# Re-timed attention schedule: three scan steps per slot, and next-stage layer norm and routing pulled into the current stage

A Trainium2 kernel in raw Bass, reviewed for correctness before it was run.

## The reference

~~~python
import numpy as np
import jax
import jax.numpy as jnp
def _softmax(x, axis=-1):
    return jax.nn.softmax(x, axis=axis)
def _gelu(x):
    return jax.nn.gelu(x, approximate=True)
def _silu(x):
    return jax.nn.silu(x)
def _sigmoid(x):
    return jax.nn.sigmoid(x)
def _layernorm(x, axis=-1, eps=1e-05):
    m = jnp.mean(x, axis=axis, keepdims=True)
    v = jnp.var(x, axis=axis, keepdims=True)
    return (x - m) / jnp.sqrt(v + eps)
def _scatter_add(tgt, idx, src, axis=0):
    return tgt.at[idx].add(src)
def _segment_sum(src, seg, n):
    return jax.ops.segment_sum(src, seg, n)
kernel_name = 'mk_macaron_d1_jaxref_r8_d4d0e9'
def setup_inputs(seed: int=0):
    np.random.seed(seed)
    _w = jnp.asarray
    def _L0_attn_setup():
        import jax, jax.numpy as jnp
        import numpy as np
        EPS = 1e-05
        key = jax.random.key(seed)
        ks = jax.random.split(key, 16)
        B, T, D = (8, 256, 128)
        Hh, KD, VD, LR, GLR = (4, 64, 128, 32, 64)
        s = 0.02
        w = lambda k, shape: jax.random.normal(k, shape, jnp.float32) * s
        return {'hidden_states': jax.random.normal(ks[0], (B, T, D), jnp.float32), 'mu_x': w(ks[1], (D,)), 'W_x1': w(ks[2], (5 * LR, D)), 'W_x2': w(ks[3], (D, 5 * LR)), 'x_bias': jnp.zeros((5, D), jnp.float32), 'W_r': w(ks[4], (KD, D)), 'W_k': w(ks[5], (KD, D)), 'W_v': w(ks[6], (VD, D)), 'W_g': w(ks[7], (VD, D)), 'A_w': w(ks[8], (GLR, D)), 'B_w': w(ks[9], (KD, GLR)), 'b_w': jnp.zeros((KD,), jnp.float32), 'bonus': w(ks[10], (Hh, KD // Hh)), 'gn_weight': jnp.ones((VD,), jnp.float32), 'gn_bias': jnp.zeros((VD,), jnp.float32), 'W_o': w(ks[11], (D, VD))}
    _L0_attn_in = _L0_attn_setup()
    def _L0_ffn_setup():
        import jax, jax.numpy as jnp
        import numpy as np
        B, N, C, F, E, K = (2, 256, 128, 512, 8, 2)
        key = jax.random.key(seed)
        k = jax.random.split(key, 6)
        xavier1 = float(np.sqrt(6.0 / (C + F)))
        xavier2 = float(np.sqrt(6.0 / (F + C)))
        return {'x': jax.random.normal(k[0], (B, N, C), dtype=jnp.float32), 'router_w': jax.random.normal(k[1], (E, C), dtype=jnp.float32) * 0.01, 'w1': jax.random.uniform(k[2], (E, F, C), dtype=jnp.float32, minval=-xavier1, maxval=xavier1), 'b1': jnp.zeros((E, F), dtype=jnp.float32), 'w2': jax.random.uniform(k[3], (E, C, F), dtype=jnp.float32, minval=-xavier2, maxval=xavier2), 'b2': jnp.zeros((E, C), dtype=jnp.float32)}
    _L0_ffn_in = _L0_ffn_setup()
    _d = {'L0_attn_hidden_states': _L0_attn_in['hidden_states'], 'L0_attn_mu_x': _L0_attn_in['mu_x'], 'L0_attn_W_x1': _L0_attn_in['W_x1'], 'L0_attn_W_x2': _L0_attn_in['W_x2'], 'L0_attn_x_bias': _L0_attn_in['x_bias'], 'L0_attn_W_r': _L0_attn_in['W_r'], 'L0_attn_W_k': _L0_attn_in['W_k'], 'L0_attn_W_v': _L0_attn_in['W_v'], 'L0_attn_W_g': _L0_attn_in['W_g'], 'L0_attn_A_w': _L0_attn_in['A_w'], 'L0_attn_B_w': _L0_attn_in['B_w'], 'L0_attn_b_w': _L0_attn_in['b_w'], 'L0_attn_bonus': _L0_attn_in['bonus'], 'L0_attn_gn_weight': _L0_attn_in['gn_weight'], 'L0_attn_gn_bias': _L0_attn_in['gn_bias'], 'L0_attn_W_o': _L0_attn_in['W_o'], 'L0_ffn_router_w': _L0_ffn_in['router_w'], 'L0_ffn_w1': _L0_ffn_in['w1'], 'L0_ffn_b1': _L0_ffn_in['b1'], 'L0_ffn_w2': _L0_ffn_in['w2'], 'L0_ffn_b2': _L0_ffn_in['b2']}
    _x0 = _d['L0_attn_hidden_states']
    _d['L0_attn_hidden_states'] = jax.random.normal(jax.random.fold_in(jax.random.key(seed), 1), (2, 1024, 128), dtype=_x0.dtype)
    del _x0
    return _d
def reference(L0_attn_hidden_states, L0_attn_mu_x, L0_attn_W_x1, L0_attn_W_x2, L0_attn_x_bias, L0_attn_W_r, L0_attn_W_k, L0_attn_W_v, L0_attn_W_g, L0_attn_A_w, L0_attn_B_w, L0_attn_b_w, L0_attn_bonus, L0_attn_gn_weight, L0_attn_gn_bias, L0_attn_W_o, L0_ffn_router_w, L0_ffn_w1, L0_ffn_b1, L0_ffn_w2, L0_ffn_b2):
    def _L0_attn_ref(hidden_states, mu_x, W_x1, W_x2, x_bias, W_r, W_k, W_v, W_g, A_w, B_w, b_w, bonus, gn_weight, gn_bias, W_o):
        import jax, jax.numpy as jnp
        import numpy as np
        EPS = 1e-05
        B, T, D = hidden_states.shape
        Hh = bonus.shape[0]
        x = hidden_states
        shifted = jnp.pad(x, ((0, 0), (1, 0), (0, 0)))[:, :T]
        delta = shifted - x
        lr = W_x1.shape[0] // 5
        z = jnp.tanh((x + delta * mu_x) @ W_x1.T).reshape(B, T, 5, lr)
        mus = jnp.einsum('blnr,dnr->blnd', z, W_x2.reshape(D, 5, lr)) + x_bias
        r_mu, w_mu, k_mu, v_mu, g_mu = (mus[:, :, i] for i in range(5))
        r = (x + delta * r_mu) @ W_r.T
        w = jnp.tanh((x + delta * w_mu) @ A_w.T) @ B_w.T + b_w
        k = (x + delta * k_mu) @ W_k.T
        v = (x + delta * v_mu) @ W_v.T
        g = (x + delta * g_mu) @ W_g.T
        K = W_r.shape[0] // Hh
        V = W_v.shape[0] // Hh
        r = r.reshape(B, T, Hh, K)
        k = k.reshape(B, T, Hh, K)
        w = -jnp.exp(w.reshape(B, T, Hh, K))
        v = v.reshape(B, T, Hh, V)
        u = bonus
        def step(S, inp):
            q_t, k_t, v_t, w_t = inp
            kv = k_t[..., :, None] * v_t[..., None, :]
            o_t = jnp.einsum('bhk,bhkv->bhv', q_t, S + u[None, :, :, None] * kv)
            S = jnp.exp(w_t)[..., None] * S + kv
            return (S, o_t)
        S0 = jnp.zeros((B, Hh, K, V), dtype=x.dtype)
        xs = (jnp.swapaxes(r, 0, 1), jnp.swapaxes(k, 0, 1), jnp.swapaxes(v, 0, 1), jnp.swapaxes(w, 0, 1))
        _, o = jax.lax.scan(step, S0, xs)
        o = jnp.swapaxes(o, 0, 1)
        mean = o.mean(-1, keepdims=True)
        var = o.var(-1, keepdims=True)
        o = (o - mean) / jnp.sqrt(var + EPS)
        o = o.reshape(B, T, Hh * V) * gn_weight + gn_bias
        o = o * jax.nn.silu(g)
        return o @ W_o.T
    def _L0_ffn_ref(x, router_w, w1, b1, w2, b2):
        import jax, jax.numpy as jnp
        import numpy as np
        B, N, C, F, E, K = (2, 256, 128, 512, 8, 2)
        Bb, Nn, Cc = x.shape
        x_flat = x.reshape(-1, Cc)
        logits = jnp.einsum('tc,ec->te', x_flat, router_w)
        probs = jax.nn.softmax(logits, axis=-1)
        top_w, top_idx = jax.lax.top_k(probs, K)
        top_w = top_w / (jnp.sum(top_w, axis=-1, keepdims=True) + 1e-09)
        h = jnp.einsum('tc,efc->tef', x_flat, w1) + b1[None]
        h = jax.nn.relu(h)
        y = jnp.einsum('tef,ecf->tec', h, w2) + b2[None]
        sel = jnp.take_along_axis(y, top_idx[:, :, None], axis=1)
        out = jnp.einsum('tkc,tk->tc', sel, top_w)
        return out.reshape(Bb, Nn, Cc)
    x = L0_attn_hidden_states
    x = x + 0.5 * _L0_ffn_ref(_layernorm(x, axis=-1), L0_ffn_router_w, L0_ffn_w1, L0_ffn_b1, L0_ffn_w2, L0_ffn_b2)
    x = x + _L0_attn_ref(_layernorm(x, axis=-1), L0_attn_mu_x, L0_attn_W_x1, L0_attn_W_x2, L0_attn_x_bias, L0_attn_W_r, L0_attn_W_k, L0_attn_W_v, L0_attn_W_g, L0_attn_A_w, L0_attn_B_w, L0_attn_b_w, L0_attn_bonus, L0_attn_gn_weight, L0_attn_gn_bias, L0_attn_W_o)
    x = x + 0.5 * _L0_ffn_ref(_layernorm(x, axis=-1), L0_ffn_router_w, L0_ffn_w1, L0_ffn_b1, L0_ffn_w2, L0_ffn_b2)
    return x
_drawn_inputs = setup_inputs
def setup_inputs(seed=0):
    import zlib
    import numpy as np
    out = dict(_drawn_inputs(seed))
    spreads = {'L0_attn_x_bias': (0.0, 0.379),
     'L0_attn_b_w': (0.0, 0.8),
     'L0_attn_gn_weight': (1.0, 0.6),
     'L0_attn_gn_bias': (0.0, 0.8),
     'L0_ffn_b1': (0.0, 0.1),
     'L0_ffn_b2': (0.0, 0.1)}
    factors = {'L0_attn_mu_x': 8.0,
     'L0_attn_W_x1': 8.0,
     'L0_attn_W_x2': 8.0,
     'L0_attn_A_w': 8.0,
     'L0_attn_B_w': 8.0,
     'L0_attn_bonus': 8.0}
    for name, (base, spread) in spreads.items():
        noise = np.random.default_rng([zlib.crc32(name.encode()), seed]).standard_normal(out[name].shape)
        drawn = base * np.exp(spread * noise) if base else spread * noise
        out[name] = jnp.asarray(drawn.astype(out[name].dtype))
    for name, factor in factors.items():
        out[name] = (out[name] * factor).astype(out[name].dtype)
    return out
~~~

## The kernel before

This version passed the check below.

Parts that the change does not touch are left out, as marked.

~~~python
from contextlib import ExitStack
import concourse.bass as bass
from concourse import mybir
ALU = mybir.AluOpType
ACT = mybir.ActivationFunctionType
AX = mybir.AxisListType
F32 = mybir.dt.float32
F32R = mybir.dt.float32r
P = 128
NB = 2
NT = 512
E, FC = 8, 4
STEPS = NB * E
KD, NH, NV = 16, 4, 32
NG, VG = 2, 16
BH = NB * NH
EPS = 1e-5
STAGES = [(0, None), (1, 0), (0, 1), (1, None)]
LN_FFN = [0, 2, 6, 10]
LN_ATT = [4, 8]
MIX = [(1, 0), (0, 0), (2, 0), (1, 1), (0, 1), (2, 1), (3, 0), (4, 0), (4, 1), (3, 1)]
MIX_AT = {0: (0, 3), 2: (3, 6), 3: (6, 9), 5: (9, 10)}
T_AN, T_Z, T_MUS, T_PR, T_SC, T_PO = 6, 15, 18, 24, 32, 51
H32, HS, QS, SS = 4, 6, 8, 4
C_ID, C_RED, C_CEN, C_AVG, C_BET, C_TIE = 0, 128, 256, 512, 640, 768
C_SEL = C_TIE + 64
C_ALL = C_SEL + VG * P
W_X1, W_X2, W_X2B, W_R, W_K, W_A, W_B = 0, 160, 288, 416, 480, 544, 608
W_V = 672
W_G = W_V + NG * NB * P
W_O = W_G + NG * NB * P
W_RT = W_O + NG * NB * P
W_B1, W_B2 = W_RT + E, W_RT + E + E * FC
W_MU, W_XB = W_B2 + E, W_B2 + E + 1
W_BW, W_U, W_GW, W_GB = W_XB + 5, W_XB + 6, W_XB + 7, W_XB + 7 + NG
W_ALL = W_GB + NG
def program(nc, xT_in, wexp_in, small_in, const_in, out):
    with ExitStack() as ctx:
        def sb(name, shape, dt=F32):
            return ctx.enter_context(nc.sbuf_tensor(name, shape, dt))
        def sem(name):
            return ctx.enter_context(nc.semaphore(name))
# ... lines 43 to 49 left out
        S = pool_a[:, 4 * NT:4 * NT + SS * (NT + 1)].rearrange("p (a n) -> p a n", a=SS)
# ... lines 51 to 53 left out
        const = sb("const", [P, C_SEL])
        sel = sb("sel", [P, VG, P], F32R)
        rwh = sb("rwh", [P, 2, E], F32R)
        mv = sb("mv", [P, 8, 2])
# ... lines 58 to 61 left out
        xnt = sb("xnt", [P, 8, P])
        aw = xnt[:, 0:4, :].rearrange("p a n -> p (a n)")
        quk = xnt[:, 4:8, :].rearrange("p a n -> p (a n)")
        xhi = sb("xhi", [P, NB, NT], F32R)
        xlo = sb("xlo", [P, NB, NT], F32R)
# ... lines 67 to 69 left out
        G = sb("G", [P, 2, NT])
# ... lines 71 to 84 left out
        U = [ctx.enter_context(nc.psum_tensor(f"U{i}", [P, NT], F32)) for i in range(3)]
        Y = [ctx.enter_context(nc.psum_tensor(f"Y{i}", [P, NT], F32)) for i in range(2)]
        R = [ctx.enter_context(nc.psum_tensor(f"R{i}", [P, NT], F32)) for i in range(2)]
        OB = ctx.enter_context(nc.psum_tensor("OB", [P, NT], F32))
        A = R + [OB]
# ... lines 90 to 129 left out
        def _(pe):
# ... lines 131 to 171 left out
            def to_tokens(bank, half, b):
                for t in range(4):
                    last = pe.transpose(A[bank][:, t * P:(t + 1) * P], xT[:, half, b, t * P:(t + 1) * P], ident)
                last.then_inc(ln_src, 1)
            def to_channels(k, bank):
                pe.wait_ge(ln_nrm, k + 1)
                for t in range(4):
                    last = pe.transpose(A[bank][:, t * P:(t + 1) * P], xnt[:, k % 2 * 4 + t, :], ident)
                last.then_inc(ln_T, 1)
            def prep_src(s, b):
# ... lines 182 to 184 left out
                if s >= 2:
                    pe.wait_ge(yo_r, NG * (s - 1))
                    pe.wait_ge(x_att, NB * (s - 1) if b else NB * (s - 2) + 1)
                to_tokens(1 - b, STAGES[s][0], b)
            def logits(s, b):
                pe.wait_ge(xn_hi, 2 * s + b + 1)
                pe.wait_ge(xn_lo, 2 * s + b + 1)
# ... lines 192 to 214 left out
            def mus_of(h, n):
# ... lines 216 to 220 left out
                if i < 4:
                    mm(A[(n + 1) % 3][:, :], w(W_X2, P, slice(32 * i, 32 * i + 32)), z0[32 * i:32 * i + 32, b, :],
                       start=True, stop=True).then_inc(mus, 1)
                else:
# ... lines 225 to 230 left out
            def proj_vbh(h, bank, at, i, g):
                for b in range(NB):
                    last = mm(A[bank][:, :], w(at + (g * NB + b) * P, P), u[:, i, b, :], start=(b == 0), stop=(b == 1))
                last.then_inc(pr, 1)
            def v_spread(h, m):
                g, j = order(m)
                if m >= 2:
                    pe.wait_ge(kv_r, h * NV + m - 1)
                else:
                    pe.wait_ge(sg_r, NG * h + (2 if m == 0 else 1))
# ... lines 241 to 243 left out
                mm(A[m % 2][:, :], sel[:, j, :], vhi[:, g, :], start=False, stop=True).then_inc(vb, 1)
            def reduce(h, n):
                pe.wait_ge(qs_r, h * NV + 4 * n + 4)
                if n == 0:
                    pe.wait_ge(e_r, h + 1)
# ... lines 249 to 262 left out
            def variance(h):
                pe.wait_ge(sq_r, NG * (h + 1))
                for g in range(NG):
                    last = mm(A[2][:, :], const[:, C_AVG:C_AVG + P], xm[:, g, :], start=(g == 0), stop=(g == 1))
                last.then_inc(var_p, 1)
            def out_proj(h):
                pe.wait_ge(yo_r, NG * (h + 1))
                for b in range(NB):
                    for g in range(NG):
                        last = mm(A[2 * (1 - b)][:, :], w(W_O + (g * NB + b) * P, P), o[:, g, :], start=(g == 0), stop=(g == 1))
                    last.then_inc(yp, 1)
            def beside(s, h, t):
                if t == 0 and s > 0:
                    logits(s, 0)
                if t == 1 and s > 0:
                    logits(s, 1)
                if s == 0:
                    if t == 40:
                        prep_src(1, 0)
                    if t == 44:
                        to_channels(LN_FFN[1], 1)
                    if t == 52:
                        prep_src(1, 1)
                    if t == 56:
                        to_channels(LN_FFN[1] + 1, 0)
                if h is None:
                    return
                k = LN_ATT[h]
                if t == T_AN:
                    for b in range(NB):
                        pe.wait_ge(acc, h * STEPS + (b + 1) * E)
                        pe.wait_ge(xn_lo, 2 * s + 2)
                        to_tokens(b, h, b)
                if t == T_AN + 6:
                    pe.wait_ge(gates, 2 * s + 2)
                    to_channels(k, 2)
                    to_channels(k + 1, 0)
                if t == T_Z:
                    z_of(h, 0)
                    z_of(h, 1)
                if t == T_Z + 1:
                    z_of(h, 2)
                if t - T_MUS in MIX_AT:
                    for n in range(*MIX_AT[t - T_MUS]):
                        mus_of(h, n)
                if t == T_PR:
                    pe.wait_ge(mterm, 10 * h + 8)
                    pe.wait_ge(u_r, 10 * h + 4)
# ... lines 311 to 313 left out
                    proj_bk(h, 0, W_R, 0)
                if t == T_PR + 1:
                    pe.wait_ge(mterm, 10 * h + 10)
                    pe.wait_ge(u_r, 10 * h + 6)
                    proj_bk(h, 1, W_K, 2)
                if t == T_PR + 3:
                    pe.wait_ge(aw_r, h + 1)
                    pe.wait_ge(u_r, 10 * h + 10)
                    proj_vbh(h, 2, W_V, 3, 0)
                    pe.wait_ge(quk_r, h + 1)
                    mm(A[1][:, :], const[:, C_BET:C_BET + P], quk[:, :], start=True, stop=True).then_inc(bet, 1)
                if t == T_PR + 4:
                    pe.wait_ge(q_r, h + 1)
                    proj_vbh(h, 0, W_V, 3, 1)
                if t == T_PR + 5:
                    pe.wait_ge(bet_c, h + 1)
                    proj_vbh(h, 1, W_G, 4, 0)
                if t == T_PR + 6:
                    pe.wait_ge(bv_r, NG * h + 1)
                    for b in range(NB):
                        hb = slice(64 * b, 64 * b + 64)
                        last = mm(A[2][hb, :], w(W_B, 64, hb), aw[hb, :], start=True, stop=True)
                    last.then_inc(wb_r, 1)
                    pe.wait_ge(bv_r, NG * h + 2)
                    proj_vbh(h, 0, W_G, 4, 1)
                if T_SC <= t < T_SC + NV // 2:
                    v_spread(h, 2 * (t - T_SC))
                    v_spread(h, 2 * (t - T_SC) + 1)
                if T_SC + 3 <= t < T_SC + 3 + NV // 2 and (t - T_SC - 3) % 2 == 0:
                    reduce(h, (t - T_SC - 3) // 2)
                if t == T_PO:
                    centre(h)
                if t == T_PO + 2:
                    variance(h)
                if t == T_PO + 7:
                    out_proj(h)
                if t == T_PO + 9:
                    for b in range(NB):
                        prep_src(s + 1, b)
            pe.wait_ge(const_l, 16)
            pe.wait_ge(x_in, 16)
            for b in range(NB):
                prep_src(0, b)
            for b in range(NB):
                to_channels(b, 1 - b)
            for b in range(NB):
                logits(0, b)
            for s, (half, h) in enumerate(STAGES):
                for i in range(STEPS):
                    g = s * STEPS + i
                    for f in range(FC):
                        ffn_up(s, i, f)
                        if g > 0:
                            ffn_down(g - 1, f)
                        beside(s, h, 4 * i + f)
                    gates_out(s, i)
                if h is not None:
                    for b in range(NB):
                        to_channels(LN_FFN[s + 1] + b, 1 - b)
            for f in range(FC):
                ffn_down(4 * STEPS - 1, f)
        @block.scalar
        def _(act):
            def split_w(e):
                act.wait_ge(w_in[e % 2], 16 * (e // 2 + 1))
                act.activation(whi[:, e].rearrange("p a f n -> p (a f n)"), wraw[:, e % 2, :], ACT.Copy).then_inc(whi_s, 1)
            def deviation(k):
                act.wait_ge(ln_var, k + 1)
                v = slice(k % 2 * 4, k % 2 * 4 + 4)
                act.activation(std[:, v], mv[:, v, 1], ACT.Sqrt, bias=epsc[:, 0:1]).then_inc(ln_std, 1)
            def ffn_hi(s, b):
                act.wait_ge(ln_T, LN_FFN[s] + b + 1)
                if s >= 1:
                    act.wait_ge(up, ((s - 1) * STEPS + (b + 1) * E) * FC)
                act.activation(xhi[:, b, :], A[1 - b][:, :], ACT.Copy).then_inc(xn_hi, 1)
            def experts_exp(s, b):
                act.wait_ge(lg_sub, 2 * s + b + 1)
                act.activation(rt[:, 1, 0:4].rearrange("p t e -> p (t e)"), rt[:, 0, 0:4].rearrange("p t e -> p (t e)"),
# ... lines 392 to 399 left out
                    act.wait_ge(down, n - HS + 1)
                bias = w(W_B1 + i % E * FC + f, 1)
                src = U[(5 * g + f) % 3][:, :]
                act.activation(h32[:, n % H32, :], src, ACT.Relu, bias=bias)
                act.activation(hhi[:, n % HS, :], src, ACT.Relu, bias=bias).then_inc(h_f, 1)
            def gate_copy(s, i):
                g = s * STEPS + i
                act.wait_ge(g_T, g + 1)
                if g >= 2:
                    act.wait_ge(comb, g - 1)
                act.activation(G[:, g % 2, :], U[(5 * g + FC) % 3][:, :], ACT.Copy).then_inc(g_c, 1)
            def beside(s, h, t):
                if s > 0 and t == 1:
                    experts_exp(s, 0)
                if s > 0 and t == 2:
                    experts_exp(s, 1)
                if s == 0:
                    if t == 41:
                        deviation(LN_FFN[1])
                    if t == 45:
                        ffn_hi(1, 0)
                    if t == 53:
                        deviation(LN_FFN[1] + 1)
                    if t == 63:
                        ffn_hi(1, 1)
                if h is None:
                    return
                k = LN_ATT[h]
                if t == T_AN + 2:
                    deviation(k)
                    deviation(k + 1)
                if t == T_AN + 6:
                    for b in range(NB):
                        act.wait_ge(ln_T, k + b + 1)
                        if h == 1 and b == 0:
                            act.wait_ge(xa_prev, 1)
                        act.activation(xa[:, b, 1:NT + 1], A[(2, 0)[b]][:, :], ACT.Copy).then_inc(xa_rdy, 1)
                if t == T_Z + 1:
                    for b in range(NB):
                        act.wait_ge(z_p, 3 * h + b + 1)
                        act.activation(z0[:, b, :], A[1 + b][:, :], ACT.Tanh).then_inc(z_r, 1)
                if t == T_Z + 2:
                    act.wait_ge(z_p, 3 * h + 3)
                    act.activation(z1, A[0][0:64, :], ACT.Tanh).then_inc(z_r, 1)
                if t == T_PR + 1:
                    act.wait_ge(pr, 7 * h + 1)
                    act.activation(aw, A[2][:, :], ACT.Tanh).then_inc(aw_r, 1)
                    act.wait_ge(pr, 7 * h + 2)
                    act.activation(q[:, :], A[0][:, :], ACT.Copy).then_inc(q_r, 1)
                    act.wait_ge(pr, 7 * h + 3)
                    act.activation(kk[:, :], A[1][:, :], ACT.Copy).then_inc(k_r, 1)
                if T_PR + 4 <= t < T_PR + 6:
                    g = t - T_PR - 4
                    if g == 0:
                        act.wait_ge(bet, h + 1)
                        act.activation(quk, A[1][:, :], ACT.Copy).then_inc(bet_c, 1)
                    act.wait_ge(pr, 7 * h + 4 + g)
                    act.activation(vhi[:, g, :], A[2 - 2 * g][:, :], ACT.Copy).then_inc(vhi_r, 1)
                if t == T_PR + 6:
                    act.wait_ge(pr, 7 * h + 6)
                    act.activation(sg[:, 0, :], A[1][:, :], ACT.Tanh, scale=0.5).then_inc(sg_t, 1)
                if t == T_PR + 7:
                    act.wait_ge(wb_r, h + 1)
                    act.activation(dec[:, :], A[2][:, :], ACT.Exp, bias=w(W_BW, 1)).then_inc(e_r, 1)
                    act.wait_ge(pr, 7 * h + 7)
                    act.activation(sg[:, 1, :], A[0][:, :], ACT.Tanh, scale=0.5).then_inc(sg_t, 1)
                    act.wait_ge(e_r, h + 1)
                    act.activation(dec[:, :], dec[:, :], ACT.Exp, scale=-1.0).then_inc(dec_r, 1)
                if t == T_PO + 1:
                    for g in range(NG):
                        act.wait_ge(cen, NG * h + g + 1)
                        act.activation(xm[:, g, :], A[g][:, :], ACT.Square).then_inc(sq_r, 1)
                if t == T_PO + 3:
                    act.wait_ge(var_p, h + 1)
                    act.activation(quk, A[2][:, :], ACT.Sqrt, bias=epsc[:, 0:1]).then_inc(sd_r, 1)
                if t == T_PO + 11:
                    for b in range(NB):
                        deviation(LN_FFN[s + 1] + b)
            act.wait_ge(setup, 1)
            deviation(0)
            deviation(1)
            split_w(0)
            ffn_hi(0, 0)
            split_w(1)
            ffn_hi(0, 1)
            experts_exp(0, 0)
            experts_exp(0, 1)
            act.wait_ge(small_l, 16)
            for s, (half, h) in enumerate(STAGES):
                for i in range(STEPS):
                    for f in range(FC):
                        relu(s, i, f)
                        beside(s, h, 4 * i + f)
                    gate_copy(s, i)
                    if s == 0 and i + 2 < E:
                        split_w(i + 2)
                if h is not None:
                    for b in range(NB):
                        ffn_hi(s + 1, b)
        @block.vector
        def _(dve):
            count = [0]
            def link(ins):
                count[0] += 1
                ins.then_inc(dch, 1)
                dve.wait_ge(dch, count[0])
            def split_w(e):
                dve.wait_ge(w_in[e % 2], 16 * (e // 2 + 1))
                dve.wait_ge(whi_s, e + 1)
                dve.tensor_tensor(wlo[:, e].rearrange("p a f n -> p (a f n)"), wraw[:, e % 2, :],
                                  whi[:, e].rearrange("p a f n -> p (a f n)"), ALU.subtract).then_inc(wlo_s, 1)
            def stats(k, bank):
                dve.wait_ge(ln_src, k + 1)
                t0 = k % 2 * 4
                for t in range(4):
                    last = dve.bn_stats(bst[:, t0 + t, :], A[bank][:, t * P:(t + 1) * P])
                link(last)
                for t in range(4):
                    last = dve.bn_aggr(mv[:, t0 + t, :], bst[:, t0 + t, :])
                last.then_inc(ln_var, 1)
            def normalise(k, bank):
                dve.wait_ge(ln_std, k + 1)
                t0 = k % 2 * 4
                link(dve.reciprocal(rstd[:, t0:t0 + 4], std[:, t0:t0 + 4]))
                for t in range(4):
                    last = dve.tensor_scalar(xnt[:, t0 + t, :], A[bank][:, t * P:(t + 1) * P],
                                             mv[:, t0 + t, 0:1], rstd[:, t0 + t:t0 + t + 1], ALU.subtract, ALU.mult)
                last.then_inc(ln_nrm, 1)
            def ffn_lo(s, b):
                dve.wait_ge(xn_hi, 2 * s + b + 1)
                dve.tensor_tensor(xlo[:, b, :], A[1 - b][:, :], xhi[:, b, :], ALU.subtract).then_inc(xn_lo, 1)
            def bc(x):
                return x.rearrange("p (t a) -> p t a", a=1).to_broadcast([P, 4, E])
            def flat(x):
                return x.rearrange("p t e -> p (t e)")
            def route_a(s, b):
                dve.wait_ge(lg, 2 * s + b + 1)
                L = A[2][:, 4 * b * E:4 * (b + 1) * E].rearrange("p (t e) -> p t e", e=E)
                link(dve.tensor_reduce(rs[:, 0, 0:4], L, AX.X, ALU.max))
                dve.tensor_tensor(rt[:, 0, 0:4], L, bc(rs[:, 0, 0:4]), ALU.subtract).then_inc(lg_sub, 1)
            def route_b(s, b):
                def r(n):
                    return rs[:, n, 0:4]
                def m(n):
                    return rt[:, n, 0:4]
                tie4 = tie[:, 0:4]
                dve.wait_ge(p_exp, 2 * s + b + 1)
                link(dve.tensor_reduce(r(1), m(1), AX.X, ALU.add))
                link(dve.reciprocal(r(2), r(1)))
                link(dve.tensor_tensor(m(2), m(1), bc(r(2)), ALU.mult))
                pp = m(2)
                for n in range(2):
                    top = r(3 + n)
                    link(dve.tensor_reduce(top, pp, AX.X, ALU.max))
                    link(dve.tensor_tensor(m(3), pp, bc(top), ALU.is_equal))
                    link(dve.tensor_tensor(m(3), m(3), tie4, ALU.mult))
                    link(dve.tensor_reduce(r(5), m(3), AX.X, ALU.max))
                    link(dve.tensor_tensor(m(4 + n), tie4, bc(r(5)), ALU.is_equal))
                    if n == 0:
                        link(dve.scalar_tensor_tensor(out=flat(m(6)), in0=flat(m(4)), scalar=-2.0, in1=flat(pp),
                                                      op0=ALU.mult, op1=ALU.add))
                        pp = m(6)
                link(dve.tensor_tensor(m(7), m(4), m(5), ALU.add))
                link(dve.tensor_tensor(m(3), m(7), m(2), ALU.mult))
                link(dve.scalar_tensor_tensor(out=r(6), in0=r(3), scalar=1e-9, in1=r(4), op0=ALU.add, op1=ALU.add))
                link(dve.reciprocal(r(7), r(6)))
                link(dve.tensor_scalar(r(5), r(7), 0.5, None, ALU.mult))
                if s >= 1:
                    dve.wait_ge(g_T, (s - 1) * STEPS + (b + 1) * E)
                dve.tensor_tensor(gate[:, 4 * b:4 * b + 4, :], m(3), bc(r(5)), ALU.mult).then_inc(gates, 1)
            def split_h(n):
                dve.wait_ge(h_f, n + 1)
                dve.tensor_tensor(hlo[:, n % HS, :], h32[:, n % H32, :], hhi[:, n % HS, :], ALU.subtract).then_inc(h_lo, 1)
            def combine(g):
# ... lines 574 to 577 left out
                dve.scalar_tensor_tensor(out=gy[:, g % 2, :], in0=Y[g % 2][:, :], scalar=w(W_B2 + g % E, 1),
                                         in1=G[:, g % 2, :], op0=ALU.add, op1=ALU.mult).then_inc(comb, 1)
            def scan(h, m):
                n = h * NV + m
                dve.wait_ge(vb, n + 1)
                dve.tensor_tensor(kv[:, n % 2, :], A[m % 2][:, :], kk[:, :], ALU.mult).then_inc(kv_r, 1)
                if n >= SS:
                    dve.wait_ge(qs_r, n - SS + 1)
                if m == 0:
                    dve.wait_ge(dec_r, h + 1)
                    if h == 1:
                        dve.wait_ge(pch, NV)
                dve.wait_ge(kv_r, n + 1)
                dve.tensor_tensor_scan(S[:, n % SS, 1:NT + 1], dec[:, :], kv[:, n % 2, :], carry[:, m:m + 1] if h else 0.0,
                                       ALU.mult, ALU.add).then_inc(st_r, 1)
            def take_o(h, g):
                dve.wait_ge(red, h * 8 + 4 * g + 4)
                dve.tensor_tensor(o[:, g, :], A[2][:, :], o[:, g, :], ALU.add).then_inc(o_r, 1)
            def group_norm(h):
                dve.wait_ge(sd_r, h + 1)
                link(dve.reciprocal(aw, quk))
                for g in range(NG):
                    link(dve.tensor_tensor(z0[:, g, :], A[g][:, :], aw, ALU.mult))
                for g in range(NG):
                    link(dve.tensor_scalar(z0[:, g, :], z0[:, g, :], w(W_GW + g, 1), w(W_GB + g, 1), ALU.mult, ALU.add))
                for g in range(NG):
                    dve.scalar_tensor_tensor(out=o[:, g, :], in0=z0[:, g, :], scalar=0.5, in1=sg[:, g, :],
                                             op0=ALU.mult, op1=ALU.mult).then_inc(yo_r, 1)
            def beside(s, h, t):
                if s > 0 and t == 0:
                    route_a(s, 0)
                if s > 0 and t == 1:
                    route_a2(s)
                if s > 0 and t == 2:
                    route_b(s, 1)
                if s == 0:
                    if t == 40:
                        stats(LN_FFN[1], 1)
                    if t == 42:
                        normalise(LN_FFN[1], 1)
                    if t == 46:
                        ffn_lo(1, 0)
                    if t == 52:
                        stats(LN_FFN[1] + 1, 0)
                    if t == 54:
                        normalise(LN_FFN[1] + 1, 0)
                    if t == 32:
                        dve.wait_ge(sel_l, 16)
                        dve.tensor_copy(sel[:, :, :].rearrange("p j n -> p (j n)"), sel_raw).then_inc(sel_r, 1)
                if h is None:
                    return
                k = LN_ATT[h]
                if t == T_AN:
                    stats(k, 0)
                    stats(k + 1, 1)
                if t == T_AN + 4:
                    normalise(k, 0)
                    normalise(k + 1, 1)
                if t == T_AN + 7:
                    dve.wait_ge(xa_rdy, 2 * h + 2)
                    if h == 0:
                        link(dve.memset(xa[:, :, 0:1], 0.0))
                    link(dve.tensor_tensor(delta[:, :, :], xa[:, :, 0:NT], xa[:, :, 1:NT + 1], ALU.subtract))
                    dve.scalar_tensor_tensor(out=xm[:, :, :], in0=delta[:, :, :], scalar=w(W_MU, 1),
                                             in1=xa[:, :, 1:NT + 1], op0=ALU.mult, op1=ALU.add).then_inc(xm_r, 1)
                if T_MUS <= t < T_MUS + 5:
                    for n in (2 * (t - T_MUS), 2 * (t - T_MUS) + 1):
                        i, b = MIX[n]
                        dve.wait_ge(mus, 10 * h + n + 1)
                        dve.scalar_tensor_tensor(out=u[:, i, b, :], in0=A[(n + 1) % 3][:, :], scalar=w(W_XB + i, 1),
                                                 in1=delta[:, b, :], op0=ALU.add, op1=ALU.mult).then_inc(mterm, 1)
                if t == T_PR + 2:
                    dve.wait_ge(q_r, h + 1)
                    dve.wait_ge(k_r, h + 1)
                    dve.scalar_tensor_tensor(out=quk, in0=q[:, :], scalar=w(W_U, 1), in1=kk[:, :],
                                             op0=ALU.mult, op1=ALU.mult).then_inc(quk_r, 1)
                if t == T_PR + 5:
                    for g in range(NG):
                        dve.wait_ge(vhi_r, NG * h + g + 1)
                        dve.tensor_tensor(vlo[:, g, :], A[2 - 2 * g][:, :], vhi[:, g, :], ALU.subtract).then_inc(vlo_r, 1)
                    dve.wait_ge(bet_c, h + 1)
                    for g in range(NG):
                        dve.tensor_tensor(o[:, g, :], A[2 - 2 * g][:, :], quk, ALU.mult).then_inc(bv_r, 1)
                if t == T_PR + 6:
                    dve.wait_ge(sg_t, NG * h + 1)
                    dve.scalar_tensor_tensor(out=sg[:, 0, :], in0=sg[:, 0, :], scalar=1.0, in1=A[1][:, :],
                                             op0=ALU.add, op1=ALU.mult).then_inc(sg_r, 1)
                if t == T_PR + 7:
                    dve.wait_ge(sg_t, NG * h + 2)
                    dve.scalar_tensor_tensor(out=sg[:, 1, :], in0=sg[:, 1, :], scalar=1.0, in1=A[0][:, :],
                                             op0=ALU.add, op1=ALU.mult).then_inc(sg_r, 1)
                    if h == 0:
                        dve.memset(S[:, :, 0:1], 0.0).then_inc(s_zero, 1)
                if T_SC <= t < T_SC + NV // 2:
                    scan(h, 2 * (t - T_SC))
                    scan(h, 2 * (t - T_SC) + 1)
                if t == T_SC + 10:
                    take_o(h, 0)
                if t == T_SC + 18:
                    take_o(h, 1)
                if t == T_PO + 4:
                    group_norm(h)
                if t == T_PO + 7:
                    for b in range(NB):
                        dve.wait_ge(yp, NB * h + b + 1)
                        dve.tensor_tensor(xT[:, h, b, :], A[2 * (1 - b)][:, :], xT[:, h, b, :], ALU.add).then_inc(x_att, 1)
                if t == T_PO + 9:
                    for b in range(NB):
                        stats(LN_FFN[s + 1] + b, 1 - b)
                if t == T_PO + 12:
                    for b in range(NB):
                        normalise(LN_FFN[s + 1] + b, 1 - b)
            def route_a2(s):
                route_b(s, 0)
                route_a(s, 1)
            dve.memset(epsc[:, :], EPS).then_inc(setup, 1)
            for b in range(NB):
                stats(b, 1 - b)
            for b in range(NB):
                normalise(b, 1 - b)
            dve.wait_ge(small_l, 16)
            link(dve.tensor_copy(rwh[:, 0, :], w(W_RT, E)))
            dve.tensor_tensor(rwh[:, 1, :], w(W_RT, E), rwh[:, 0, :], ALU.subtract).then_inc(rw_r, 1)
            ffn_lo(0, 0)
            split_w(0)
            ffn_lo(0, 1)
            for b in range(NB):
                route_a(0, b)
                route_b(0, b)
            split_w(1)
            for s, (half, h) in enumerate(STAGES):
                for i in range(STEPS):
                    g = s * STEPS + i
                    for f in range(FC):
                        split_h(g * FC + f)
                        if g > 0 and f == FC - 1:
                            combine(g - 1)
                        beside(s, h, 4 * i + f)
                    if s == 0 and i + 2 < E:
                        split_w(i + 2)
                if s == 0:
                    ffn_lo(1, 1)
                if h is not None:
                    for b in range(NB):
                        ffn_lo(s + 1, b)
            combine(4 * STEPS - 1)
        @block.gpsimd
        def _(pool):
            def add_y(g):
                s, i = divmod(g, STEPS)
                pool.wait_ge(comb, g + 1)
                if g >= 1:
                    pool.wait_ge(acc, g)
                dst = xT[:, STAGES[s][0], i // E, :]
                pool.tensor_tensor(dst, dst, gy[:, g % 2, :], ALU.add).then_inc(acc, 1)
            def read_state(h, m):
                n = h * NV + m
                pool.wait_ge(st_r, n + 1)
                if n >= QS:
# ... lines 737 to 739 left out
                else:
                    pool.wait_ge(seed, m + 1)
                pool.tensor_tensor(qs[:, n % QS, :], q[:, :], S[:, n % SS, 0:NT], ALU.mult).then_inc(qs_r, 1)
            def seed_state(m):
                n = NV + m
                pool.wait_ge(pch, m + 1)
                pool.wait_ge(qs_r, n - SS + 1)
                pool.tensor_copy(S[:, n % SS, 0:1], carry[:, m:m + 1]).then_inc(seed, 1)
            def beside(s, h, t):
                if h is None:
                    return
                if T_MUS <= t < T_MUS + 5:
                    for n in (2 * (t - T_MUS), 2 * (t - T_MUS) + 1):
                        i, b = MIX[n]
                        pool.wait_ge(mterm, 10 * h + n + 1)
                        pool.tensor_tensor(u[:, i, b, :], u[:, i, b, :], xa[:, b, 1:NT + 1], ALU.add).then_inc(u_r, 1)
                        if h == 0 and n == 9:
                            pool.wait_ge(u_r, 10)
                            pool.tensor_copy(xa[:, :, 0:1], xa[:, :, NT:NT + 1]).then_inc(xa_prev, 1)
                if t == T_SC:
                    if h == 0:
                        pool.wait_ge(s_zero, 1)
                    else:
                        pool.wait_ge(pr, 14)
                        for m in range(2):
                            seed_state(m)
                if T_SC <= t < T_SC + NV // 2:
                    for m in (2 * (t - T_SC), 2 * (t - T_SC) + 1):
                        read_state(h, m)
                        if h == 1 and m + 2 < NV:
                            seed_state(m + 2)
            for s, (half, h) in enumerate(STAGES):
                for i in range(STEPS):
                    g = s * STEPS + i
                    for f in range(FC):
                        if g > 0 and f == FC - 1:
                            add_y(g - 1)
                        beside(s, h, 4 * i + f)
            add_y(4 * STEPS - 1)
def order(m):
    g, r = divmod(m, VG)
    n, c = divmod(r, 4)
    return g, 4 * c + n
def lay_out(d):
    import numpy as np
    f = np.float32
    x = np.asarray(d["L0_attn_hidden_states"])
    xT = np.ascontiguousarray(x.reshape(NB, 2, NT, P).transpose(3, 1, 0, 2).reshape(P, 2 * NB * NT))
    w1, w2 = np.asarray(d["L0_ffn_w1"]), np.asarray(d["L0_ffn_w2"])
    wexp = np.zeros((P, E, 2, FC, P), f)
    wexp[:, :, 0] = w1.reshape(E, FC, P, P).transpose(3, 0, 1, 2)
    wexp[:, :, 1] = w2.reshape(E, P, FC, P).transpose(3, 0, 2, 1)
# ... lines 792 to 801 left out
    for at, name in ((W_V, "W_v"), (W_G, "W_g")):
        v = s[:, at:at + NG * NB * P].reshape(P, NG, NB, VG, NB, NH)
        src = g[name].reshape(NH, NG, VG, P).transpose(3, 1, 2, 0)
        for b in range(NB):
            v[:, :, b, :, b, :] = src
        s[:, at:at + NG * NB * P] = v.reshape(P, -1)
    v = np.zeros((VG, NB, NH, NG, NB, P), f)
    src = g["W_o"].reshape(P, NH, NG, VG).transpose(3, 1, 2, 0)
    for b in range(NB):
        v[:, b, :, :, b, :] = src
# ... lines 812 to 817 left out
    s[:, W_BW] = np.tile(g["b_w"], NB)
    s[:, W_U] = np.tile(g["bonus"].reshape(-1), NB)
    for at, name in ((W_GW, "gn_weight"), (W_GB, "gn_bias")):
        src = g[name].reshape(NH, NG, VG).transpose(2, 0, 1)
        s[:, at:at + NG] = np.broadcast_to(src[:, None], (VG, NB, NH, NG)).reshape(P, NG)
    c = np.zeros((P, C_ALL), f)
    eye = np.eye(P, dtype=f)
    c[:, C_ID:C_ID + P] = eye
    bh_v, v_of = np.arange(P) % BH, np.arange(P) // BH
    bh_k = np.arange(P) // KD
    for j in range(VG):
        c[:, C_SEL + j * P:C_SEL + (j + 1) * P] = (v_of[:, None] == j) & (bh_v[:, None] == bh_k[None, :])
    for n in range(4):
        cols = np.arange(32)
# ... lines 832 to 837 left out
    c[:, C_TIE:C_TIE + 64] = np.tile(E - np.arange(E), 8)[None, :]
    return {"xT_dram": xT, "wexp_dram": wexp.reshape(P, -1), "small_dram": s, "const_dram": c}
def kernel(**inputs):
# ... lines 841 to 845 left out
    args = [nc.dram_tensor(n, a.shape, F32, kind="ExternalInput").ap() for n, a in arrays.items()]
    out = nc.dram_tensor("out_dram", (P, 2 * NB * NT), F32, kind="ExternalOutput").ap()
# ... lines 848 to 852 left out
~~~

## The change

The attention work that rides beside each FFN stage is packed tighter. Its phase offsets move earlier, and the state recurrence issues three value columns per slot through a shared `scanned(t)` helper instead of two. The room gained at the end of the stage is used to transpose, split and route the first batch of the next stage before that stage starts, so its gates are ready at step 0. Group norm is cut into three parts and routing of the second batch is spread over slots 2 to 4, so that no single slot holds the FFN pipeline for long.

~~~diff
--- before.py
+++ after.py
@@ -19,9 +19,11 @@
 LN_FFN = [0, 2, 6, 10]
 LN_ATT = [4, 8]
 MIX = [(1, 0), (0, 0), (2, 0), (1, 1), (0, 1), (2, 1), (3, 0), (4, 0), (4, 1), (3, 1)]
 MIX_AT = {0: (0, 3), 2: (3, 6), 3: (6, 9), 5: (9, 10)}
-T_AN, T_Z, T_MUS, T_PR, T_SC, T_PO = 6, 15, 18, 24, 32, 51
+T_AN, T_Z, T_MUS, T_PR, T_SC, T_PO = 5, 13, 15, 21, 28, 41
+T_LG = [48, 61, 61]
+SC = 3
 H32, HS, QS, SS = 4, 6, 8, 4
 C_ID, C_RED, C_CEN, C_AVG, C_BET, C_TIE = 0, 128, 256, 512, 640, 768
 C_SEL = C_TIE + 64
 C_ALL = C_SEL + VG * P
@@ -271,11 +273,11 @@
                     for g in range(NG):
                         last = mm(A[2 * (1 - b)][:, :], w(W_O + (g * NB + b) * P, P), o[:, g, :], start=(g == 0), stop=(g == 1))
                     last.then_inc(yp, 1)
             def beside(s, h, t):
-                if t == 0 and s > 0:
-                    logits(s, 0)
-                if t == 1 and s > 0:
+                if s < 3 and t == T_LG[s]:
+                    logits(s + 1, 0)
+                if t == 2 and s > 0:
                     logits(s, 1)
                 if s == 0:
                     if t == 40:
                         prep_src(1, 0)
@@ -335,22 +337,25 @@
                         last = mm(A[2][hb, :], w(W_B, 64, hb), aw[hb, :], start=True, stop=True)
                     last.then_inc(wb_r, 1)
                     pe.wait_ge(bv_r, NG * h + 2)
                     proj_vbh(h, 0, W_G, 4, 1)
-                if T_SC <= t < T_SC + NV // 2:
-                    v_spread(h, 2 * (t - T_SC))
-                    v_spread(h, 2 * (t - T_SC) + 1)
-                if T_SC + 3 <= t < T_SC + 3 + NV // 2 and (t - T_SC - 3) % 2 == 0:
-                    reduce(h, (t - T_SC - 3) // 2)
+                for m in scanned(t):
+                    v_spread(h, m)
+                for m in scanned(t - 2):
+                    if m % 4 == 3:
+                        reduce(h, m // 4)
                 if t == T_PO:
                     centre(h)
                 if t == T_PO + 2:
                     variance(h)
-                if t == T_PO + 7:
+                if t == T_PO + 9:
                     out_proj(h)
-                if t == T_PO + 9:
+                if t == T_PO + 11:
                     for b in range(NB):
                         prep_src(s + 1, b)
+                if t == T_PO + 17:
+                    for b in range(NB):
+                        to_channels(LN_FFN[s + 1] + b, 1 - b)
             pe.wait_ge(const_l, 16)
             pe.wait_ge(x_in, 16)
             for b in range(NB):
                 prep_src(0, b)
@@ -366,11 +371,8 @@
                         if g > 0:
                             ffn_down(g - 1, f)
                         beside(s, h, 4 * i + f)
                     gates_out(s, i)
-                if h is not None:
-                    for b in range(NB):
-                        to_channels(LN_FFN[s + 1] + b, 1 - b)
             for f in range(FC):
                 ffn_down(4 * STEPS - 1, f)
         @block.scalar
         def _(act):
@@ -408,11 +410,11 @@
                 if g >= 2:
                     act.wait_ge(comb, g - 1)
                 act.activation(G[:, g % 2, :], U[(5 * g + FC) % 3][:, :], ACT.Copy).then_inc(g_c, 1)
             def beside(s, h, t):
-                if s > 0 and t == 1:
-                    experts_exp(s, 0)
-                if s > 0 and t == 2:
+                if s < 3 and t == T_LG[s] + 1:
+                    experts_exp(s + 1, 0)
+                if s > 0 and t == 3:
                     experts_exp(s, 1)
                 if s == 0:
                     if t == 41:
                         deviation(LN_FFN[1])
@@ -471,11 +473,13 @@
                         act.activation(xm[:, g, :], A[g][:, :], ACT.Square).then_inc(sq_r, 1)
                 if t == T_PO + 3:
                     act.wait_ge(var_p, h + 1)
                     act.activation(quk, A[2][:, :], ACT.Sqrt, bias=epsc[:, 0:1]).then_inc(sd_r, 1)
-                if t == T_PO + 11:
+                if t == T_PO + 13:
                     for b in range(NB):
                         deviation(LN_FFN[s + 1] + b)
+                if t == T_PO + 18:
+                    ffn_hi(s + 1, 0)
             act.wait_ge(setup, 1)
             deviation(0)
             deviation(1)
             split_w(0)
@@ -493,10 +497,9 @@
                     gate_copy(s, i)
                     if s == 0 and i + 2 < E:
                         split_w(i + 2)
                 if h is not None:
-                    for b in range(NB):
-                        ffn_hi(s + 1, b)
+                    ffn_hi(s + 1, 1)
         @block.vector
         def _(dve):
             count = [0]
             def link(ins):
@@ -592,24 +595,30 @@
                                        ALU.mult, ALU.add).then_inc(st_r, 1)
             def take_o(h, g):
                 dve.wait_ge(red, h * 8 + 4 * g + 4)
                 dve.tensor_tensor(o[:, g, :], A[2][:, :], o[:, g, :], ALU.add).then_inc(o_r, 1)
-            def group_norm(h):
-                dve.wait_ge(sd_r, h + 1)
-                link(dve.reciprocal(aw, quk))
+            def group_norm(h, part):
                 for g in range(NG):
-                    link(dve.tensor_tensor(z0[:, g, :], A[g][:, :], aw, ALU.mult))
-                for g in range(NG):
-                    link(dve.tensor_scalar(z0[:, g, :], z0[:, g, :], w(W_GW + g, 1), w(W_GB + g, 1), ALU.mult, ALU.add))
-                for g in range(NG):
-                    dve.scalar_tensor_tensor(out=o[:, g, :], in0=z0[:, g, :], scalar=0.5, in1=sg[:, g, :],
-                                             op0=ALU.mult, op1=ALU.mult).then_inc(yo_r, 1)
+                    if part == 0:
+                        if g == 0:
+                            dve.wait_ge(sd_r, h + 1)
+                            link(dve.reciprocal(aw, quk))
+                        ins = dve.tensor_tensor(z0[:, g, :], A[g][:, :], aw, ALU.mult)
+                    if part == 1:
+                        ins = dve.tensor_scalar(z0[:, g, :], z0[:, g, :], w(W_GW + g, 1), w(W_GB + g, 1), ALU.mult, ALU.add)
+                    if part == 2:
+                        dve.scalar_tensor_tensor(out=o[:, g, :], in0=z0[:, g, :], scalar=0.5, in1=sg[:, g, :],
+                                                 op0=ALU.mult, op1=ALU.mult).then_inc(yo_r, 1)
+                if part < 2:
+                    link(ins)
             def beside(s, h, t):
-                if s > 0 and t == 0:
-                    route_a(s, 0)
-                if s > 0 and t == 1:
-                    route_a2(s)
+                if s < 3 and t == T_LG[s]:
+                    route_a(s + 1, 0)
+                if s < 3 and t == T_LG[s] + 2:
+                    route_b(s + 1, 0)
                 if s > 0 and t == 2:
+                    route_a(s, 1)
+                if s > 0 and t == 4:
                     route_b(s, 1)
                 if s == 0:
                     if t == 40:
                         stats(LN_FFN[1], 1)
@@ -667,30 +676,27 @@
                     dve.scalar_tensor_tensor(out=sg[:, 1, :], in0=sg[:, 1, :], scalar=1.0, in1=A[0][:, :],
                                              op0=ALU.add, op1=ALU.mult).then_inc(sg_r, 1)
                     if h == 0:
                         dve.memset(S[:, :, 0:1], 0.0).then_inc(s_zero, 1)
-                if T_SC <= t < T_SC + NV // 2:
-                    scan(h, 2 * (t - T_SC))
-                    scan(h, 2 * (t - T_SC) + 1)
-                if t == T_SC + 10:
-                    take_o(h, 0)
-                if t == T_SC + 18:
-                    take_o(h, 1)
-                if t == T_PO + 4:
-                    group_norm(h)
-                if t == T_PO + 7:
+                for m in scanned(t):
+                    scan(h, m)
+                for m in scanned(t - 2):
+                    if m % VG == VG - 1:
+                        take_o(h, m // VG)
+                if T_PO + 5 <= t < T_PO + 8:
+                    group_norm(h, t - T_PO - 5)
+                if t == T_PO + 9:
                     for b in range(NB):
                         dve.wait_ge(yp, NB * h + b + 1)
                         dve.tensor_tensor(xT[:, h, b, :], A[2 * (1 - b)][:, :], xT[:, h, b, :], ALU.add).then_inc(x_att, 1)
-                if t == T_PO + 9:
-                    for b in range(NB):
-                        stats(LN_FFN[s + 1] + b, 1 - b)
-                if t == T_PO + 12:
-                    for b in range(NB):
-                        normalise(LN_FFN[s + 1] + b, 1 - b)
-            def route_a2(s):
-                route_b(s, 0)
-                route_a(s, 1)
+                if T_PO + 11 <= t < T_PO + 13:
+                    b = t - T_PO - 11
+                    stats(LN_FFN[s + 1] + b, 1 - b)
+                if T_PO + 15 <= t < T_PO + 17:
+                    b = t - T_PO - 15
+                    normalise(LN_FFN[s + 1] + b, 1 - b)
+                if t == T_PO + 19:
+                    ffn_lo(s + 1, 0)
             dve.memset(epsc[:, :], EPS).then_inc(setup, 1)
             for b in range(NB):
                 stats(b, 1 - b)
             for b in range(NB):
@@ -717,10 +723,9 @@
                         split_w(i + 2)
                 if s == 0:
                     ffn_lo(1, 1)
                 if h is not None:
-                    for b in range(NB):
-                        ffn_lo(s + 1, b)
+                    ffn_lo(s + 1, 1)
             combine(4 * STEPS - 1)
         @block.gpsimd
         def _(pool):
             def add_y(g):
@@ -762,21 +767,22 @@
                     else:
                         pool.wait_ge(pr, 14)
                         for m in range(2):
                             seed_state(m)
-                if T_SC <= t < T_SC + NV // 2:
-                    for m in (2 * (t - T_SC), 2 * (t - T_SC) + 1):
-                        read_state(h, m)
-                        if h == 1 and m + 2 < NV:
-                            seed_state(m + 2)
+                for m in scanned(t):
+                    read_state(h, m)
+                    if h == 1 and m + 2 < NV:
+                        seed_state(m + 2)
             for s, (half, h) in enumerate(STAGES):
                 for i in range(STEPS):
                     g = s * STEPS + i
                     for f in range(FC):
                         if g > 0 and f == FC - 1:
                             add_y(g - 1)
                         beside(s, h, 4 * i + f)
             add_y(4 * STEPS - 1)
+def scanned(t):
+    return range(min(max(SC * (t - T_SC), 0), NV), min(max(SC * (t - T_SC + 1), 0), NV))
 def order(m):
     g, r = divmod(m, VG)
     n, c = divmod(r, 4)
     return g, 4 * c + n
~~~

## The check

The check is the build for the chip, then a run in the instruction-level simulator with its race detector on. The run must end, and the outputs must be finite and agree with the reference within bounds. The ways it can end:

A. it passes
B. a data race: two accesses to the same memory (SBUF, PSUM or DRAM) that nothing orders, a PSUM bank conflict among them
C. a semaphore race: a wait that different increments can meet, or an increment or clear that is not ordered with a wait and can change what the wait sees
D. deadlock or hang: instructions wait on each other for ever, whether the build finds the cycle, the simulator stops, or the run times out
E. NaN or inf turns up in an output or on the way
F. wrong values: finite, but they differ from the reference by more than the check allows
G. a read of memory that was never written or still holds another tile's data, or an access out of bounds
H. the build refuses the kernel: no space, an operand or instruction that the hardware rules do not allow, or a check of the builder such as low-precision accumulation
I. the chip stops the program with an error

## The review, before the run

Slots are t = 4i+f. An ACT `gate_copy` follows each slot with t%4 = 3 and needs the PE's `gates_out` from after that slot. PE work in such a slot must therefore never wait on DVE or ACT work of a later slot.

**Scan coverage.** `scanned(t)` gives 0-2 at t=28, then three per slot, and 30-31 at t=38. All 32 values appear once and in order on PE, DVE and Pool. Reduces land at t = 31, 32, 33, 35, 36, 37, 39, 40; `take_o` lands at 35 and 40; `centre` is at 41.

**Scan ring, the likeliest deadlock.**
- Eight `qs` slots mean `read_state(8)` (Pool, t=30) needs the first reduce, which PE issues at t=31.
- Before that reduce, PE issues `v_spread` 9-11. The last needs `kv_r` 10, the product of scan 9, so scan 8 must be done, which needs `qs_r` 5. Pool supplies 8 without any reduce.
- In general, at slot 28+k PE needs reads only up to 3k-5 for `v_spread` and 3k-4 for a reduce. These depend on reduces at least two slots older.
- Pool stalls again at t=34 (read 20, reduce at 35). `v_spread` 23 needs only read 16, covered by the reduce at 33.
- A stalled Pool does not stop `combine`, if `gy` reuse depends on `add_y` two steps back.

**T_SC now equals T_PR+7.** DVE places the `sg` update and the `S` memset before the scans. PE's `v_spread(0)` waits for `sg_r`, which needs ACT t=28, which needs PE t=27. There is no cycle. Pool still waits for `s_zero`, or for `pr` 14 in the second pass.

**T_MUS at 15 changes the alignment.** DVE t=16 waits for `mus_of(3)` at PE t=17, and DVE t=19 for `mus_of(9)` at PE t=20. The second crosses a step, but `combine` and `split_h(19)` come first, and PE t=20 needs only `split_h(16)` and the t=18 `mterm`. The `z1` tanh at ACT t=15 precedes `gate_copy(3)`.

**Bank A[2].** `out_proj` is read by the `x_att` add at t=50. `logits(s+1,0)` at 61 waits for `xn_lo`, incremented by DVE at 60. `logits(s,1)` at t=2 waits for the `xn_lo` that DVE increments after `route_a(s,0)`. `to_channels(k,2)` at t=11 still waits for `gates` 2s+2. In stage 0, slot 48 finds A[2] idle.

**Banks A[0] and A[1].** `prep_src` waits for `yo_r` and `x_att`. `to_channels` at 58 waits for `ln_nrm`. The next `to_tokens` waits for `xn_lo` 2s+2.

**Early overwrite of `xhi[:,0]` and `xlo[:,0]`.** `ffn_hi(s+1,0)` at 59 waits for `up` at (16s+8)·4, so batch 0's last matmul is finished. `ffn_lo` follows through `xn_hi`.

**Gates.** `route_b(s+1,0)` waits for `g_T` 16s+8 before overwriting `gate[:,0:4]`. Counts of `lg`, `lg_sub`, `p_exp` and `gates` keep their old order. `rt` and `rs` are reused only after `p_exp`.

**Group norm.** Linking only the second write of each part relies on in-order completion, as `stats` already does. `z0` and `aw` are ordered, and `yo_r` still counts two per pass.

**`xnt` aliases.** `aw` and `quk` have been consumed by t=46, before `normalise` rewrites `xnt` at 56-57.

**Numerics.** The same operations run on the same operands; only the issue slots move.

**Least trusted place.** `route_b(s,1)` now runs at DVE t=4, after `gates_out(s,0)`. If the unseen body of `gates_out` waited for both batches' gates, PE, ACT and DVE would lock. The separate `pe.wait_ge(gates, 2 * s + 2)` at T_AN+6 would then be redundant, and `route_b`'s `g_T` wait is per batch, so a per-batch wait is the likely form. The unseen `o_r` wait before the fifth reduce is likewise implied by the old schedule.

A 0.87, B 0.03, C 0.01, D 0.06, E 0.005, F 0.015, G 0.005, H 0.004, I 0.001.

Forecast: A

## The result

The version passed the check.

## Which parts matter

Each of these was run through the same check:

- the change without its part at lines 339 to 353 (from `if T_SC <= t < T_SC + NV // 2:`) of the kernel before: deadlocked ("DeadlockException: Deadlock detected! / simulate(): machine quiescent with 43 timeline(s) still parked — deadlock: /   core 0 I-1427: parked on DeviceAcquire { device: Engine { engine: PE, component: WAIT_STAGE }, role: OTHER, parts: DeviceParts { mask: 65535, mode: 0 } }")

## Why

The change holds because every engine was re-timed by the same constants and each moved access kept a semaphore that orders it.

**Pace of the recurrence.** PE, DVE and Pool all walk `scanned(t)`, so columns 0 to 31 fall in slots 28 to 38 on all three. With `for m in scanned(t - 2):` the reduces fall in slots 31 to 40 and `take_o` in 35 and 40, before `centre(h)` at `T_PO` = 41. At slot 31 PE issues `v_spread` 9 to 11 and then the first reduce. `v_spread(11)` waits for `kv_r` 10, so scan 8 must be done, which needs `qs_r` 5. Pool reaches that before it needs any reduce.

**The run with lines 339 to 353 left out.** It deadlocked, with PE among the parked. That part bundles several things: the three-column pace on PE, the later `out_proj` and `prep_src`, and the new `to_channels` at `T_PO + 17`.

One stall follows from printed lines alone. The removal of `to_channels` at the end of the stage is a separate part and stayed in. `ln_T` then gets two increments before the stages, two in stage 0 and two in stage 1, so 6.
- On ACT, `ffn_hi(2, 0)` at slot 59 of stage 1 waits for `ln_T` 7.
- On PE, `logits(2, 0)` at slot 61 stands before the next `to_channels`, in stage 2. It waits for `xn_hi` 5, which that `ffn_hi` would raise.

Each waits for the other. An earlier stall is likely too: PE at two columns per slot issues `v_spread(26)` at slot 41, while DVE asks for it at slot 36. PE's slot 41 first issues `ffn_down(g-1, 1)` on the hidden tile of slot 37, which DVE has not split. That body is left out, so the run does not say which stall came first.

**Early `xhi` and `xlo`.** `act.wait_ge(up, ((s - 1) * STEPS + (b + 1) * E) * FC)` makes the slot-59 write for batch 0 wait until its last up-projection, slot 31, is done. Batch 1 stays at the end of the stage. At slot 59 ACT would wait for slot 63's up-projection, and PE would run out of `U` banks that only ACT frees (not run).

**Bank `A[2]`.** `logits(s+1, 0)` at slot 61 waits for `xn_lo`, raised by DVE at slot 60, after the `x_att` adds of slot 50 read the bank. `logits(s, 1)` at slot 2 shares the bank with `route_a(s, 0)`. It waits for `xn_lo` 2s+2, which DVE raises after that `route_a`. PE's slot-2 `ffn_down` uses the hidden tile of slot 62, which DVE splits after slot 61, so it may order the two as well; its body is left out.

**Gates.** `dve.wait_ge(g_T, (s - 1) * STEPS + (b + 1) * E)` holds the last write of `route_b(s+1, 0)`, into `gate`, until the first eight gate outputs of stage s are done. `route_b(s, 1)` now sits at DVE slot 4, after PE's `gates_out(s, 0)`. The pass shows that this first output does not need batch 1's gates.

**T_AN at 5.** The wait on `acc` needs the previous stage's last `combine` and `add_y`, both in slot 3. At slot 2 PE would wait for work behind its own slot-3 `ffn_down` (not run).

The evidence does not separate the pieces of the one part tested, and no run that leaves out another part is shown.

## On a chip

The pass says nothing of speed on a chip, and no chip run is shown. The thinner linking in `group_norm`, where only the second write of a part is waited on, agrees with the Trainium skill page "VectorE: DVE Perf Modes", which measured that a semaphore or one intervening Vector operation removes the stale same-engine read; this kernel's own sequence was not measured.

## The review in hindsight

The forecast was right. The step that decided it was the walk of the scan ring with numbers: "`v_spread` 9-11. The last needs `kv_r` 10, the product of scan 9, so scan 8 must be done, which needs `qs_r` 5." It checked the first reduce against the ring depth instead of trusting the shared helper.

Its "Least trusted place", `route_b(s,1)` behind `gates_out(s,0)`, is closed by the pass: a wait for both batches there would have locked.

One rule was stated too narrowly: "PE work in such a slot must therefore never wait on DVE or ACT work of a later slot", tied to slots with t%4 = 3 through `gate_copy`. It holds for DVE and ACT work in every slot, because ACT opens each slot with a relu of the `U` tile that PE fills in that same slot, and DVE opens it with `split_h`, which waits for that relu. This did not harm the result.

The review also did not point out that moving `to_channels` takes two edits that stand or fall together.

## What to carry to other kernels

When a hand-synchronised schedule is re-paced, walk every engine's loop slot by slot at the new pace, because a producer left at the old pace can leave the others parked for good. When an instruction moves to another place in the code, count its semaphore up to each wait on it: here the removal without the insertion leaves `ln_T` at 6 when stage 1 waits for 7. A run that leaves out a part holding several edits shows only that the part is needed as a whole.
